# A change to a kernel

A Trainium2 kernel in raw Bass. Each change is traced through the code before it is run; then its result is given, and at the end why.

## The inputs

From the reference program:

~~~python
kernel_name = 'mk_hybrid_d1_jaxref_r8_27f811'
~~~

The reference program's inputs, by name, type and shape:

~~~text
L0_attn_a_x: float32 [8, 256, 128]
L0_attn_a_w_in_g: float32 [384, 128]
L0_attn_a_b_in_g: float32 [384]
L0_attn_a_w_out_g: float32 [128, 128]
L0_attn_a_b_out_g: float32 [128]
L0_attn_a_w_in_l: float32 [384, 128]
L0_attn_a_b_in_l: float32 [384]
L0_attn_a_w_out_l: float32 [128, 128]
L0_attn_a_b_out_l: float32 [128]
L0_attn_a_w_f: float32 [128, 256]
L0_attn_a_b_f: float32 [128]
L0_attn_b_w_qkv: float32 [128, 512]
L0_attn_b_b_qkv: float32 [512]
L0_attn_b_w_g: float32 [128, 256]
L0_attn_b_b_g: float32 [256]
L0_attn_b_w_p: float32 [256, 128]
L0_attn_b_b_p: float32 [128]
L0_ffn_cn_w1: float32 [128, 128]
L0_ffn_cn_b1: float32 [128]
L0_ffn_cn_w2: float32 [128, 64]
L0_ffn_cn_b2: float32 [64]
L0_ffn_cn_w3: float32 [64, 32]
L0_ffn_cn_b3: float32 [32]
L0_ffn_cn_w4: float32 [32, 1]
L0_ffn_cn_b4: float32 [1]
L0_ffn_gc_w1: float32 [128, 64]
L0_ffn_gc_b1: float32 [64]
L0_ffn_gc_w2: float32 [64, 32]
L0_ffn_gc_b2: float32 [32]
L0_ffn_gc_w3: float32 [32, 1]
L0_ffn_gc_b3: float32 [1]
L0_ffn_adaptive_range: float32 [1]
~~~

## The kernel

This version passes the check below. Parts that the changes do not touch are left out, as marked.

~~~python
from contextlib import ExitStack
import concourse.bass as bass
from concourse import mybir
F32 = mybir.dt.float32
F32R = mybir.dt.float32r
ALU = mybir.AluOpType
ACT = mybir.ActivationFunctionType
AX_X = mybir.AxisListType.X
P = 128
BATCH, SEQ, E = 8, 256, 128
TOK = BATCH * SEQ
TILES = TOK // P
UT = 512
UNITS = TOK // UT
TPU = UT // P
EPS = 1e-5
AH, AD = 16, 8
# ... lines 18 to 23 left out
    at, out = 0, {}
# ... lines 25 to 28 left out
W_ATT, W_ATT_N = columns([
    ("in_l", 3 * E), ("in_g", 3 * E), ("b_in_l", 2), ("b_in_g", 2),
    ("out_g", E), ("out_l", E), ("f_g", E), ("f_l", E), ("b_v_g", P), ("b_v_l", P), ("b_out_g", P), ("b_out_l", P), ("b_f", E)])
W_REST, W_REST_N = columns([
# ... lines 33 to 37 left out
CONST, CONST_N = columns([
    ("ident", P), ("cos_q", SEQ), ("sin_q", SEQ), ("cos_k", SEQ), ("sin_k", SEQ),
    ("heads", 2 * E), ("causal", P), ("mean", 32), ("spread", 4 * P), ("centre", P), ("sign", 1)])
class Chain:
    def __init__(self, eng, sem):
        self.eng, self.sem, self.n = eng, sem, 0
    def after(self, ins):
# ... lines 45 to 47 left out
def layernorm_buffers(nc, ctx):
    sb = lambda name, shape: ctx.enter_context(nc.sbuf_tensor(f"ln_{name}", shape, F32))
# ... lines 50 to 53 left out
class LayerNorm:
    def __init__(self, nc, ctx, mem, tag):
        def sem(name):
            return ctx.enter_context(nc.semaphore(f"{tag}_{name}"))
        self.nc, self.x_res, self.bank = nc, mem["x_res"], None
        self.ident = mem["const"][:, CONST["ident"][0]:CONST["ident"][0] + P]
        ln = mem["ln"]
        self.xn, self.xt, self.stats, self.mv = ln["xn"], ln["xt"], ln["stats"], ln["mv"]
        self.std, self.rstd, self.shift, self.eps = ln["std"], ln["rstd"], ln["shift"], ln["eps"]
# ... lines 63 to 65 left out
        self.xn_ready = sem("xn_ready")
        self.turned = sem("turned")
        self.xt_ready = sem("xt_ready")
    def statistics(self, chain, u):
        nc = self.nc
        for i in range(TPU * u, TPU * (u + 1)):
            last = nc.vector.bn_stats(self.stats[:, i, :], self.x_res[:, i, :])
        chain.after(last)
        for i in range(TPU * u, TPU * (u + 1)):
            last = nc.vector.bn_aggr(self.mv[:, i, :], self.stats[:, i, :])
        last.then_inc(self.var_ready, 1)
# ... lines 77 to 84 left out
    def normalise(self, act, u):
        act.wait_ge(self.rstd_ready, u + 1)
        for i in range(TPU * u, TPU * (u + 1)):
            self.nc.scalar.activation(self.xn[:, i, :], self.x_res[:, i, :], ACT.Identity,
                                      scale=self.rstd[:, i:i + 1], bias=self.shift[:, i:i + 1]
                                      ).then_inc(self.xn_ready, 1)
    def normalise_on_vector(self, dve, chain, u):
        nc = self.nc
        tiles = slice(TPU * u, TPU * (u + 1))
        dve.wait_ge(self.std_ready, u + 1)
        chain.after(nc.vector.reciprocal(self.rstd[:, tiles], self.std[:, tiles]))
        for i in range(TPU * u, TPU * (u + 1)):
            nc.vector.tensor_scalar(self.xn[:, i, :], self.x_res[:, i, :], self.mv[:, i, 0:1],
                                    self.rstd[:, i:i + 1], ALU.subtract, ALU.mult).then_inc(self.xn_ready, 1)
    def deviation(self, act, u):
        tiles = slice(TPU * u, TPU * (u + 1))
        act.wait_ge(self.var_ready, u + 1)
        self.nc.scalar.activation(self.std[:, tiles], self.mv[:, tiles, 1], ACT.Sqrt, bias=self.eps[:, 0:1]
                                  ).then_inc(self.std_ready, 1)
    def turn(self, pe, u):
        pe.wait_ge(self.xn_ready, TPU * (u + 1))
        for t in range(TPU):
            ins = pe.transpose(self.bank(u)[:, P * t:P * (t + 1)], self.xn[:, TPU * u + t, :], self.ident)
        ins.then_inc(self.turned, 1)
    def copy(self, act, u):
        act.wait_ge(self.turned, u + 1)
        self.nc.scalar.copy(self.xt[:, UT * u:UT * (u + 1)], self.bank(u)[:, :]).then_inc(self.xt_ready, 1)
# ... lines 112 to 114 left out
HALVES = 2 * BATCHES
HT = UT // 2
# ... lines 117 to 121 left out
def attention_events():
# ... lines 123 to 126 left out
    add = lambda v, c, *ev: more.setdefault((v, c), []).extend(ev)
# ... lines 128 to 143 left out
    ev = [("xt", 0)] + [("proj", 0, part) for part in "kqv"] + [("load", 0)]
    ev += [("proj", 1, part) for part in "kqv"] + [("load", 1), ("load", 2)]
    ev += maxima(0) + [("minus", 0), ("shift", 0)] + maxima(1) + [("minus", 1), ("shift", 1)]
    for v in range(HALVES):
        spread = maxima(v + 2) if v + 2 < HALVES else []
# ... lines 149 to 168 left out
    at = tail.index(("evac", HALVES - 1)) + 1
    ev += tail[:at] + early + tail[at:] + [("next_stats", last), ("next_norm", last), ("next_xt", last)]
    return ev, chunks, banks
def attention_stage(nc, mem, dram, x_in, ln, ln_next):
    events, chunks, banks = attention_events()
# ... lines 174 to 179 left out
        elif e[0] in ("xt", "proj", "max", "shift", "fuse", "next_xt"):
            keys.append(e)
    use = {key: n for n, key in enumerate(keys)}
    mine = [key for key in keys if key[0] not in ("xt", "next_xt")]
    filled = {key: n + 1 for n, key in enumerate(mine)}
    with ExitStack() as ctx:
        def sb(name, shape, dt=F32):
            return ctx.enter_context(nc.sbuf_tensor(name, shape, dt))
        def ps(name, shape):
            return ctx.enter_context(nc.psum_tensor(name, shape, F32))
        def sem(name):
            return ctx.enter_context(nc.semaphore(name))
        x_res, wa, const = mem["x_res"], mem["w_att"], mem["const"]
# ... lines 193 to 204 left out
        rec = sb("a_rec", [P, AH * UT // P])
# ... lines 206 to 208 left out
        bias = sb("a_bias", [P, E])
# ... lines 210 to 212 left out
        ln.bank = lambda u: work[use[("xt", u)] % 3]
        ln_next.bank = lambda u: work[use[("next_xt", u)] % 3]
        xt = ln.xt
# ... lines 216 to 243 left out
        block = ctx.enter_context(nc.Block())
# ... lines 245 to 265 left out
        def _(sp):
# ... lines 267 to 281 left out
            for e in events:
# ... lines 283 to 295 left out
                elif e[0] == "load":
                    v = e[1]
                    u, b = unit_of(v), v // 2 % 2
                    cols = slice(HT * b, HT * (b + 1))
# ... lines 300 to 317 left out
                elif e[0] == "shift":
                    v = e[1]
                    cols = slice(HT * (v // 2 % 2), HT * (v // 2 % 2 + 1))
# ... lines 321 to 331 left out
                elif e[0] == "o_load":
# ... lines 333 to 340 left out
                    for dst, at, n in ((o_val[0:96, :], 0, 24), (o_val[96:P, :], P * UT, 8)):
                        sp.dma_start(dst, bass.AP(o, at, [[32 * UT, AJ], [UT, n], [1, UT]])).then_inc(val_loaded, 16)
                elif e[0] == "r_store":
                    b = e[1]
                    sp.wait_ge(rec_ready, b + 1)
                    if b >= 1:
                        sp.wait_ge(rec_loaded, 16 * b)
                    sp.dma_start(dram["r"], rec[:, :]).then_inc(r_stored, 16)
                elif e[0] == "r_load":
                    b = e[1]
                    sp.wait_ge(r_stored, 16 * (b + 1))
# ... lines 352 to 354 left out
        def _(pool):
            nc.gpsimd.memset(ln.eps[:, :], EPS).then_inc(eps_set, 1)
            nc.gpsimd.memset(qbd[0][:, 2:4, :, :].bitcast(F32), 0.0).then_inc(zeroed, 1)
            nc.gpsimd.memset(qbd[1][:, :, :, :].bitcast(F32), 0.0).then_inc(zeroed, 1)
            for i in range(4):
                nc.gpsimd.memset(vx[i][:, :, :, :], 0.0).then_inc(pool_chain, 1)
                pool.wait_ge(pool_chain, 1 + i)
                for g in range(AG):
                    last = nc.gpsimd.memset(vx[i][:, :, 4 * g:4 * g + 4, 24 + g], 1.0)
                last.then_inc(zeroed, 1)
            for e in events:
                if e[0] == "biases":
                    pool.wait_ge(bias_ready, 1)
                    pool.wait_ge(ln.xn_ready, TILES)
                    for i in range(TILES):
                        ins = nc.gpsimd.tensor_tensor(x_res[:, i, :], x_res[:, i, :], bias[:, :], ALU.add)
                    ins.then_inc(bias_added, 1)
                elif e[0] == "scale":
                    b = e[1]
                    pool.wait_ge(val_loaded, 32 * (b + 1))
                    pool.wait_ge(rec_loaded, 16 * (b + 1))
                    if b >= 2:
                        pool.wait_ge(work_mm, filled[("fuse", b - 2)])
                    nc.gpsimd.tensor_tensor(o_nrm[b % 2][:, :], o_val[:, :], o_rec[:, :], ALU.mult
                                            ).then_inc(o_scaled, 1)
        @block.vector
        def _(dve):
            chain = Chain(dve, dve_chain)
# ... lines 383 to 388 left out
            for e in events:
# ... lines 390 to 396 left out
                elif e[0] == "proj" and e[2] != "v":
# ... lines 398 to 403 left out
                    nc.vector.scalar_tensor_tensor(
                        out=lo[k][:, :], in0=bank[:, :], scalar=wa[:, at:at + 1],
                        in1=hi[k][:, :].bitcast(F32), op0=ALU.add, op1=ALU.subtract).then_inc(lo_ready, 1)
                elif e[0] == "weights":
                    bank = in_bank(dve, ("bias",))
                    dve.wait_ge(w_out_loaded, 16)
                    nc.vector.tensor_tensor(bias[:, :], bank[:, 0:E], wa[:, col("b_f")], ALU.add).then_inc(bias_ready, 1)
# ... lines 411 to 427 left out
                elif e[0] == "r_store":
# ... lines 429 to 432 left out
                    nc.vector.reciprocal(rec[:, :], den[:, :]).then_inc(rec_ready, 1)
                elif e[0] == "fuse":
# ... lines 435 to 438 left out
                    nc.vector.tensor_tensor(xs, bank[:, 0:SEQ], xs, ALU.add).then_inc(x_done, 1)
        @block.scalar
        def _(act):
# ... lines 442 to 444 left out
            for e in events:
# ... lines 446 to 474 left out
                elif e[0] == "weights":
                    for n, k in enumerate("gl"):
                        bank = in_bank(act, ("w", k))
                        nc.scalar.copy(w_out[k][:, :], bank[:, 0:E]).then_inc(w_ready, 1)
                elif e[0] == "shift":
# ... lines 480 to 483 left out
                    nc.scalar.copy(mrow[:, :], bank[0:32, 0:HT]).then_inc(mrow_ready, 1)
                elif e[0] == "exp":
                    _, v, c, half = e
# ... lines 487 to 491 left out
                    nc.scalar.activation(probs[n % 4][:, 512 * half:512 * (half + 1)], st[m % 3][:, :],
                                         ACT.Exp, scale=A_SCALE).then_inc(probs_ready, 1)
# ... lines 494 to 502 left out
        def _(pe):
# ... lines 504 to 554 left out
            for e in events:
# ... lines 556 to 561 left out
                elif e[0] == "proj":
# ... lines 563 to 565 left out
                    pe.wait_ge(ln.xt_ready, u // 2 + 1)
# ... lines 567 to 589 left out
                elif e[0] == "max":
# ... lines 591 to 598 left out
                    own = slice(HT * b, HT * (b + 1)) if kind_of(u) == "g" else slice(at, at + P)
# ... lines 600 to 616 left out
                elif e[0] == "fuse":
                    b = e[1]
                    bank = fill(e)
                    pe.wait_ge(o_scaled, b + 1)
                    for t in range(2):
                        for i, k in enumerate(KINDS):
                            at = HT * i + P * t
                            ins = pe.matmul(bank[:, P * t:P * (t + 1)], o_nrm[b % 2][:, at:at + P],
                                            w_out[k][:, :], start=(i == 0), stop=(i == 1))
# ... lines 626 to 632 stand in the diff
        ev += [("q", c), ("q", d)] if m == 0 else []
# ... lines 634 to 643 stand in the diff
           ("poly", 1), ("alpha", 2), ("alpha", 3), ("add", 1), ("stats", 0), ("stats", 1),
# ... lines 645 to 652 stand in the diff
        done[e] = seen[e[0]]
    with ExitStack() as ctx:
        def sb(name, shape):
            return ctx.enter_context(nc.sbuf_tensor(f"{tag}_{name}", shape, F32))
        def ps(name, shape):
            return ctx.enter_context(nc.psum_tensor(f"{tag}_{name}", shape, F32))
        def sem(name):
            return ctx.enter_context(nc.semaphore(f"{tag}_{name}"))
        x_res, w, const = mem["x_res"], mem["w_rest"], mem["const"]
        wcol = lambda name: w[:, W_REST[name][0]:sum(W_REST[name])]
        sign = const[:, CONST["sign"][0]:CONST["sign"][0] + 1]
        each = lambda name, shape=(P, UT): [sb(f"{name}{t}", list(shape)) for t in range(UNITS)]
        t_sb, c_sb, q_sb, g1 = each("t"), each("c"), each("q"), each("g1")
        u_sb = [each(f"u{n}_") for n in range(CYCLES - 1)]
        xp = sb("xp", [P, TOK])
        g2 = [sb(f"g2{i}", [P, UT]) for i in range(PAIRS)]
        g3 = sb("gelu3", [P, UT])
        txn, axn = sb("txn", [P, TILES, E]), sb("axn", [P, TILES, E])
        c1s, c1m = sb("c1s", [P, E]), sb("c1m", [P, E])
        ctx_sum, gh1, gh2 = sb("ctx", [P, BATCH]), sb("gh1", [64, BATCH]), sb("gh2", [32, BATCH])
        tg, k0 = sb("tg", [P, BATCH]), sb("k0", [P, BATCH])
        k1, k7, hb4, hg3 = sb("k1", [P, 1]), sb("k7", [P, 1]), sb("hb4", [P, 1]), sb("hg3", [P, 1])
        zs = [sb(f"zs{i}", [P, CYCLES, 2 * TPU]) for i in range(PAIRS)]
        ts = [sb(f"ts{i}", [P, CYCLES, 2 * TPU]) for i in range(PAIRS)]
        ct = [sb(f"ct{i}", [P, CYCLES, 2 * TPU]) for i in range(PAIRS)]
        ab = [sb(f"ab{i}", [P, 6, 2 * TPU]) for i in range(PAIRS)]
        pa = [ps(f"pa{t}", [P, UT]) for t in range(UNITS)]
        p2 = [ps(f"p2{i}", [P, UT]) for i in range(PAIRS)]
# ... lines 681 to 686 stand in the diff
        xp_loaded = sem("xp_loaded")
        ctx_ready = sem("ctx_ready")
        glob_mm = sem("glob_mm")
        glob_act = sem("glob_act")
        k0_ready = sem("k0_ready")
        a_mm = sem("a_mm")
        acc_mm = sem("acc_mm")
        g1_ready = sem("g1_ready")
        l2_mm, l3_mm = sem("l2_mm"), sem("l3_mm")
        g2_ready, g3_ready = sem("g2_ready"), sem("g3_ready")
# ... lines 697 to 701 left out
        ab_ready = sem("ab_ready")
        axn_ready = sem("axn_ready")
        beta_added = sem("beta_added")
        x_done = sem("x_done")
        stored = sem("stored")
        dve_chain = sem("dve_chain")
# ... lines 708 to 716 stand in the diff
                    tiles = slice(TPU * u, TPU * (u + 1))
# ... lines 718 to 728 stand in the diff
            TS(c1s[:, :], wcol("c1p"), sign, None, ALU.mult)
# ... lines 730 to 747 stand in the diff
                    for b in range(2):
                        cols = slice(SEQ * b, SEQ * (b + 1))
                        ins = TS(c_sb[t][:, cols], t_sb[t][:, cols], k1[:, 0:1], k0[:, 2 * t + b:2 * t + b + 1],
                                 ALU.mult, ALU.add)
                    chain.after(ins)
                    moved = ln.xt[:, UT * t:UT * (t + 1)] if n == 0 else q_sb[t][:, :]
# ... lines 754 to 760 stand in the diff
                        op0=ALU.mult, op1=ALU.add))
                elif e[0] == "zcopy":
                    _, i, n = e
                    dve.wait_ge(zc_mm, done[("zc", i, n)])
                    for k, bank in enumerate((p2[i], p3[i])):
                        ins = nc.vector.tensor_copy(zs[i][:, n, TPU * k:TPU * (k + 1)], bank[:, 0:TPU])
                    ins.then_inc(zc_ready, 1)
                elif e[0] == "poly":
# ... lines 769 to 784 left out
                    TT(s[:, 5, :], s[:, 1, :], s[:, 0, :], ALU.add).then_inc(ab_ready, 1)
# ... lines 786 to 795 left out
                elif e[0] == "add":
# ... lines 797 to 799 left out
                    tiles = slice(TPU * u, TPU * (u + 1))
                    TT(x_res[:, tiles, :], x_res[:, tiles, :], axn[:, tiles, :], ALU.add).then_inc(x_done, 1)
                elif e[0] == "stats" and ln_next is not None:
                    dve.wait_ge(x_done, e[1] + 1)
                    ln_next.statistics(chain, e[1])
                elif e[0] == "norm" and ln_next is not None:
                    ln_next.reciprocals(dve, chain, e[1])
# ... lines 807 to 816 stand in the diff
                    else:
                        act.wait_ge(acc_mm, done[("acc", t, n - 1)])
                    gelu(g1[t][:, :], pa[t][:, :], wcol("b1")).then_inc(g1_ready, 1)
                elif e[0] == "g2":
                    _, i, n = e
                    act.wait_ge(l2_mm, done[("l2", i, n)])
                    gelu(g2[i][:, :], p2[i][:, :], wcol("b2")).then_inc(g2_ready, 1)
                elif e[0] == "g3":
                    _, i, n = e
                    act.wait_ge(l3_mm, done[("l3", i, n)])
# ... lines 827 to 842 stand in the diff
                    nc.scalar.activation(t_sb[t][:, :], pz(t)[:, :], ACT.Tanh, bias=hb4[:, 0:1], scale=0.5
                                         ).then_inc(t_ready, 1)
                elif e[0] == "tcol":
                    i = e[1]
                    act.wait_ge(zc_ready, done[("zcopy", i, CYCLES - 1)])
                    nc.scalar.activation(ts[i][:, :, :], zs[i][:, :, :], ACT.Tanh, bias=hb4[:, 0:1], scale=0.5
                                         ).then_inc(tcol_ready, 1)
                elif e[0] == "alpha":
                    u = e[1]
                    act.wait_ge(ab_ready, u // 2 + 1)
                    for k in range(TPU):
                        n, t = TPU * u + k, TPU * (u % 2) + k
                        ins = nc.scalar.activation(axn[:, n, :], ln.xn[:, n, :], ACT.Copy,
                                                   scale=ab[u // 2][:, 4, t:t + 1])
                    ins.then_inc(axn_ready, 1)
                elif e[0] == "norm" and ln_next is not None:
                    ln_next.deviation(act, e[1])
                    ln_next.normalise(act, e[1])
                elif e[0] == "xt" and ln_next is not None:
                    ln_next.copy(act, e[1])
        @block.tensor
        def _(pe):
            pe.wait_ge(mem["rest_loaded"], 32)
# ... lines 866 to 886 stand in the diff
                        pe.wait_ge(zc_ready, done[("zcopy", i, n - 1)])
                    for k in range(2):
                        pe.wait_ge(g1_ready, done[("g1", 2 * i + k, n)])
                        ins = pe.matmul(p2[i][64 * k:64 * k + 64, :], wcol("c2"), g1[2 * i + k][:, :],
                                        start=True, stop=True)
                    ins.then_inc(l2_mm, 1)
                elif e[0] == "l3":
# ... lines 894 to 900 stand in the diff
                    _, i, n = e
                    pe.wait_ge(g3_ready, done[("g3", i, n)])
                    for t in (2 * i, 2 * i + 1):
                        own = slice(32 * t, 32 * t + 32)
                        ins = pe.matmul(pz(t)[:, :], wcol("c4r")[own, P * (t % 2):P * (t % 2 + 1)], g3[own, :],
                                        start=True, stop=True)
                    ins.then_inc(z_mm, 1)
                elif e[0] == "zc":
                    _, i, n = e
                    pe.wait_ge(g3_ready, done[("g3", i, n)])
                    if n < CYCLES - 1:
                        pe.wait_ge(t_ready, max(done[("tanh", t, n)] for t in (2 * i, 2 * i + 1)))
                    for k in range(TPU):
                        for t in (2 * i, 2 * i + 1):
                            own = slice(32 * t, 32 * t + 32)
# ... lines 916 to 918 left out
                elif e[0] == "acc":
                    _, t, n = e
                    pe.wait_ge(small_ready, 1)
                    pe.wait_ge(g1_ready, done[("g1", t, n)])
                    pe.wait_ge(u_ready, done[("c", t, n)])
                    pe.matmul(pa[t][:, :], (c1s, c1m)[n][:, :], u_sb[n][t][:, :], start=False, stop=True,
                              skip_group_check=True).then_inc(acc_mm, 1)
                elif e[0] == "xt" and ln_next is not None:
                    u = e[1]
                    pe.wait_ge(g1_ready, done[("g1", u, CYCLES - 1)])
                    ln_next.turn(pe, u)
PROJ = ("q", "qs", "k", "ks", "v0", "v1", "g0", "g1")
HG = 2
ITEMS = [(pair, hg) for hg in range(HG) for pair in range(TPU // 2)]
RI = len(ITEMS)
def retention_events():
    ev = []
    for u in range(UNITS + 1):
        after = {}
# ... lines 938 to 943 stand in the diff
                if i + 1 < len(ITEMS):
                    ev.append(("s", u, i + 1))
                ev.append(("o", u, i))
                if ITEMS[i][0] == TPU // 2 - 1:
                    ev.append(("evac", u, ITEMS[i][1]))
                ev += after.get(i, [])
# ... lines 950 to 958 stand in the diff
        def ps(name, shape):
            return ctx.enter_context(nc.psum_tensor(f"r_{name}", shape, F32))
        def sem(name):
            return ctx.enter_context(nc.semaphore(f"r_{name}"))
        x_res, w, const = mem["x_res"], mem["w_rest"], mem["const"]
        wcol = lambda name: w[:, W_REST[name][0]:sum(W_REST[name])]
        ccol = lambda name: const[:, CONST[name][0]:sum(CONST[name])]
        def again(ap, n):
            return bass.AP(ap.tensor, ap.offset, [list(ap.ap[0]), [0, n], list(ap.ap[1])])
        rot = {k: sb(f"{k}r", [P, TOK]) for k in "qk"}
        turned = [[sb(f"{k}{i}", [P, UT]) for i in range(2)] for k in "qk"]
        parity = sb("parity", [P, 2])
# ... lines 971 to 984 stand in the diff
        events = retention_events()
        handed = {u - 2: u for u in HANDED}
        first = [("w_v",), ("b_v",)]
        for u in range(UNITS):
            first += [(k, u) for k in PROJ] + ([("xt", handed[u])] if u in handed else [])
# ... lines 990 to 1001 left out
        before, last_in = {}, {}
# ... lines 1003 to 1007 left out
        ln.bank = lambda u: wide[place[("xt", u)]]
        ln_next.bank = lambda u: wide[place[("next_xt", u)]]
# ... lines 1010 to 1031 left out
        block = ctx.enter_context(nc.Block())
# ... lines 1033 to 1035 left out
        def read(key):
# ... lines 1037 to 1044 left out
            if kind == "spread":
                return gated_ready, HG * u + key[2] + 1
            return {"xt": ln.xt_ready, "var": std_ready, "kt": ktok_ready, "u": kv_ready, "proj": x_done, "next_xt": ln_next.xt_ready}[kind], u + 1
        @block.gpsimd
        def _(pool):
            for u in range(UNITS):
                for n, k in enumerate("qk"):
                    pool.wait_ge(part_ready, 4 * u + 2 * n + 2)
                    nc.gpsimd.tensor_tensor(rot[k][:, UT * u:UT * (u + 1)], turned[n][0][:, :], turned[n][1][:, :],
                                            ALU.add).then_inc(rot_ready, 1)
            for i in range(TILES):
# ... lines 1056 to 1069 stand in the diff
            chain = Chain(dve, dve_chain)
            for u in HANDED:
                ln.reciprocals(dve, chain, u)
            by_head = ccol("heads").rearrange("p (a h v) -> p h a v", a=RH // 2, h=2)
            for h in range(2):
                nc.vector.tensor_reduce(parity[:, h:h + 1], by_head[:, h, :, 0], AX_X, ALU.add).then_inc(parity_ready, 1)
# ... lines 1076 to 1078 left out
            for u in range(UNITS):
                for n, k in enumerate("qk"):
                    if u > 0:
                        dve.wait_ge(rot_ready, 2 * (u - 1) + n + 1)
                    for i, (key, table) in enumerate([(k, "cos_" + k), (k + "s", "sin_" + k)]):
                        bank = in_bank(dve, (key, u))
                        nc.vector.scalar_tensor_tensor(
                            out=turned[n][i][:, :].rearrange("p (b t) -> p b t", b=2),
                            in0=bank[:, :].rearrange("p (b t) -> p b t", b=2), scalar=wcol("b" + key),
                            in1=again(ccol(table), 2), op0=ALU.add, op1=ALU.mult).then_inc(part_ready, 1)
                for half in range(2):
# ... lines 1090 to 1092 left out
                    nc.vector.tensor_tensor(val[:, i:i + 2, :], bank[:, :].rearrange("p (t v) -> p t v", t=2),
                                            again(b_v[:, :], 2), ALU.add).then_inc(val_ready, 1)
            for e in events:
                if e[0] == "u":
# ... lines 1097 to 1100 left out
                    nc.vector.tensor_tensor(kv[u % 2][:, :, :], bank[:, :].rearrange("p (t v) -> p t v", t=2),
                                            again(ccol("heads"), 2), ALU.mult).then_inc(kv_ready, 1)
                elif e[0] == "s":
# ... lines 1104 to 1108 left out
                    nc.vector.tensor_tensor(masked[n % 3][:, :, :, :, :].rearrange("p a t h i -> p (a t h) i"),
                                            s_bank[n % 2][:, :, :, :, :].rearrange("p a t h i -> p (a t h) i"),
                                            again(ccol("causal"), 8), ALU.mult).then_inc(masked_ready, 1)
                elif e[0] == "rec":
                    u = e[1]
                    dve.wait_ge(std_ready, u + 1)
                    if u > 0:
                        dve.wait_ge(work_mm, filled[("spread", u - 1, HG - 1)])
                    nc.vector.reciprocal(rec[:, :], std[:, :]).then_inc(rec_ready, 1)
                elif e[0] == "spread":
                    u = e[1]
                    in_bank(dve, e + (HG - 1,))
                    for hg in range(HG):
                        bank = wide[place[e + (hg,)]]
                        dve.wait_ge(swish_ready, HG * u + hg + 1)
                        nc.vector.tensor_tensor(gated[hg][:, :], bank[:, :], gated[hg][:, :], ALU.mult
                                                ).then_inc(gated_ready, 1)
                elif e[0] == "proj":
# ... lines 1127 to 1130 left out
                    nc.vector.tensor_tensor(xs, bank[:, :], xs, ALU.add).then_inc(x_done, 1)
# ... lines 1132 to 1136 left out
        def _(act):
            for u in HANDED:
                ln.deviation(act, u)
            for u in HANDED:
                ln.normalise(act, u)
            act.wait_ge(parity_ready, 2)
            for u in range(UNITS):
                cols = slice(UT * u, UT * (u + 1))
                act.wait_ge(rot_ready, 2 * u + 1)
                for h in range(2):
                    nc.scalar.activation(qbd[:, h, cols], rot["q"][:, cols], ACT.Identity, scale=parity[:, h:h + 1]
                                         ).then_inc(qbd_ready, 1)
# ... lines 1149 to 1155 stand in the diff
            for e in events:
                if e[0] == "kt":
                    bank = in_bank(act, e)
                    if e[1] >= 2:
                        act.wait_ge(work_mm, filled[("u", e[1] - 2)])
                    nc.scalar.copy(ktok[e[1] % 2][:, :, :].rearrange("p a b -> p (a b)"), bank[:, 0:2 * P]
                                   ).then_inc(ktok_ready, 1)
                elif e[0] == "evac":
                    _, u, hg = e
                    n = HG * u + hg
                    act.wait_ge(o_mm, RI * u + (TPU // 2) * (hg + 1))
                    if u > 0:
                        act.wait_ge(swish_ready, n - 1)
                        act.wait_ge(work_mm, filled[("var", u - 1)])
                    nc.scalar.activation(sq[hg][:, :], o_bank[hg][:, :], ACT.Square).then_inc(sq_ready, 1)
                    nc.scalar.copy(o_sb[hg][:, :], o_bank[hg][:, :]).then_inc(o_ready, 1)
                elif e[0] == "var":
                    u = e[1]
                    bank = in_bank(act, e)
                    if u > 0:
                        act.wait_ge(rec_ready, u)
                    nc.scalar.activation(std[:, :], bank[:, 0:SEQ], ACT.Sqrt, bias=ln.eps[:, 0:1]).then_inc(std_ready, 1)
                elif e[0] == "next_xt":
                    ln_next.deviation(act, e[1])
                    ln_next.copy(act, e[1])
        @block.tensor
        def _(pe):
# ... lines 1183 to 1192 left out
            for u in range(UNITS):
                cols = slice(UT * u, UT * (u + 1))
                pe.wait_ge(ln.xt_ready, u + 1)
                for k in ("q", "qs", "k", "ks"):
                    pe.matmul(fill((k, u))[:, :], wcol(k), ln.xt[:, cols], start=True, stop=True).then_inc(work_mm, 1)
# ... lines 1198 to 1211 left out
            for e in events:
# ... lines 1213 to 1220 left out
                elif e[0] == "s":
# ... lines 1222 to 1225 left out
                    if n == 0:
                        pe.wait_ge(part_ready, 4 * UNITS)
                        pe.wait_ge(val_ready, 2 * UNITS)
                        pe.wait_ge(gate_ready, HG * UNITS)
# ... lines 1230 to 1248 left out
                elif e[0] == "o":
                    _, u, i = e
                    n, (pair, hg) = RI * u + i, ITEMS[i]
                    if pair == 0 and u > 0:
                        pe.wait_ge(o_ready, HG * (u - 1) + hg + 1)
# ... lines 1254 to 1266 left out
                elif e[0] == "var":
                    u = e[1]
                    bank = fill(e)
                    pe.wait_ge(sq_ready, HG * (u + 1))
# ... lines 1271 to 1276 left out
                elif e[0] == "spread":
# ... lines 1278 to 1280 left out
                    for b in range(2):
                        for hg in range(HG):
                            own = slice(64 * hg, 64 * hg + 64)
# ... lines 1284 to 1288 left out
                elif e[0] == "proj":
                    u = e[1]
                    bank = fill(e)
                    pe.wait_ge(gated_ready, HG * (u + 1))
# ... lines 1293 to 1300 left out
def build(nc, ins, out):
    parts = nc.dram_tensor("scratch_parts", (2, 2, AH * 32, UT), F32, kind="Internal").ap()
# ... lines 1303 to 1306 left out
    with ExitStack() as ctx:
        mem = {
            "x_res": ctx.enter_context(nc.sbuf_tensor("x_res", [P, TILES, E], F32)),
            "w_att": ctx.enter_context(nc.sbuf_tensor("w_att", [P, W_ATT_N], F32)),
            "w_rest": ctx.enter_context(nc.sbuf_tensor("w_rest", [P, W_REST_N], F32)),
            "const": ctx.enter_context(nc.sbuf_tensor("const", [P, CONST_N], F32)),
            "rest_loaded": ctx.enter_context(nc.semaphore("rest_loaded")),
        }
        mem["ln"] = layernorm_buffers(nc, ctx)
# ... lines 1316 to 1323 stand in the diff
    aux[:, 0, 0:2] = 1.0
    window = np.arange(UT) % P // WIN
    for bit in range(3):
        on = (window >> bit & 1).astype(np.float32)
        aux[0, 1, 2 + 2 * bit], aux[0, 1, 3 + 2 * bit] = on, 1 - on
        aux[0, 0, 2 + 2 * bit], aux[0, 0, 3 + 2 * bit] = -FAR * (1 - on), -FAR * on
    f32 = np.float32
    pos = np.arange(SEQ, dtype=f32)
    half = E // 2
    scale_vec = (np.arange(0, E, 2, dtype=f32) + f32(0.4 * E)) / f32(1.4 * E)
    scale = scale_vec[None, :].astype(np.float64) ** (pos[:, None].astype(np.float64) / 512.0)
# ... lines 1335 to 1345 left out
    const = np.zeros((P, CONST_N), np.float32)
    def put(name, a):
        at, n = CONST[name]
# ... lines 1349 to 1367 left out
        at, n = spec[name]
# ... lines 1369 to 1371 left out
def kernel(**inputs):
# ... lines 1373 to 1379 left out
    spread = lambda v: np.broadcast_to(v[None, :], (P, v.shape[0]))
# ... lines 1381 to 1390 left out
    turn = (np.arange(E) + 64) % E
# ... lines 1392 to 1397 left out
    for half in range(2):
# ... lines 1399 to 1405 left out
        "gb1": a["f_gc_b1"][:, None], "gb2": a["f_gc_b2"][:, None], "gb3": tile(a["f_gc_b3"], P),
# ... lines 1407 to 1410 left out
    aux, const = _constants()
    nc = _bacc.Bacc("TRN2", target_bir_lowering=False, num_devices=1)
    arrays = {"x": a["a_x"].reshape(TOK, E), "w_att": att, "w_rest": rest, "aux": aux, "const": const}
    ins = {n: nc.dram_tensor("in_" + n, v.shape, F32, kind="ExternalInput").ap() for n, v in arrays.items()}
# ... lines 1415 to 1418 left out
~~~

## The check

Each version is built for the chip and then run in the instruction-level simulator with its race detector on. The run must end, and the outputs must be finite and agree with the reference within bounds. A version can fail by a data race, a semaphore race, a deadlock, NaN or inf, wrong values, a read of memory that it has not written, or a refusal by the build. The simulator fills memory that was never written with NaN and refuses most reads of bytes that still belong to an earlier tile.

## Change 1, to the kernel above

~~~diff
--- before.py
+++ after.py
@@ -626,7 +626,7 @@
                     ins.then_inc(work_mm, 1)
 CYCLES, PAIRS = 3, UNITS // 2
 HANDED = (2, 3)
-def coupled_events(retention_follows):
+def coupled_events(retention_follows, late):
     def slot(i, n, k, m):
         c, d = 2 * k, 2 * k + 1
         ev = [("tanh", c, m), ("tanh", d, m), ("l2", i, n), ("zc", k, m), ("c", c, m), ("c", d, m), ("zcopy", k, m)]
@@ -634,10 +634,22 @@
         ev += [("g2", i, n), ("l3", i, n), ("acc", c, m), ("acc", d, m), ("g3", i, n), ("g1", c, m + 1)]
         ev += [("z", i, n) if n < CYCLES - 1 else ("zc", i, n), ("g1", d, m + 1)]
         return ev
-    ev = [("a", 0), ("a", 1), ("g1", 0, 0), ("g1", 1, 0), ("ctx",), ("l2", 0, 0), ("a", 2), ("glob", 0), ("g2", 0, 0),
-          ("l3", 0, 0), ("glob", 1), ("a", 3), ("glob", 2), ("g3", 0, 0), ("g1", 2, 0), ("z", 0, 0), ("g1", 3, 0)]
-    for n in range(CYCLES - 1):
-        ev += slot(1, n, 0, n) + [("twist",)] * (n == 0) + slot(0, n + 1, 1, n)
+    globs = lambda i, *steps: [("glob", i, n) for n in steps]
+    if late:
+        ev = [("r_rec",), ("r_dev", 2), ("a", 0), ("a", 1), ("g1", 0, 0), ("r_swish",), ("r_norm", 2), ("g1", 1, 0), ("r_spread",),
+              ("r_turn", 2), ("r_gated",), ("l2", 0, 0), ("ctx", 0), ("r_proj",), ("g2", 0, 0), *globs(0, 0), ("l3", 0, 0), ("a", 2),
+              *globs(0, 1), ("g1", 2, 0), ("g3", 0, 0), ("z", 0, 0), *globs(0, 2), ("r_stats",), ("r_dev", 3), ("r_norm", 3),
+              ("tanh", 0, 0), ("tanh", 1, 0), ("r_turn", 3), ("a", 3), ("g1", 3, 0), ("zc", 0, 0), ("c", 0, 0), ("ctx", 1), ("c", 1, 0),
+              ("zcopy", 0, 0), *globs(1, 0), ("l2", 1, 0), *globs(1, 1, 2)]
+        done = {e for e in ev}
+        ev += [e for e in slot(1, 0, 0, 0) if e not in done]
+    else:
+        ev = [("a", 0), ("a", 1), ("g1", 0, 0), ("g1", 1, 0), ("ctx", 0), ("ctx", 1), ("l2", 0, 0), ("a", 2), *globs(0, 0), *globs(1, 0),
+              ("g2", 0, 0), ("l3", 0, 0), *globs(0, 1), *globs(1, 1), ("a", 3), *globs(0, 2), *globs(1, 2), ("g3", 0, 0), ("g1", 2, 0),
+              ("z", 0, 0), ("g1", 3, 0)] + slot(1, 0, 0, 0)
+    ev += [("twist",)] + slot(0, 1, 1, 0)
+    for n in range(1, CYCLES - 1):
+        ev += slot(1, n, 0, n) + slot(0, n + 1, 1, n)
     last = CYCLES - 1
     ev += [("zcopy", 0, last), ("l2", 1, last), ("tcol", 0), ("poly", 0), ("g2", 1, last), ("l3", 1, last), ("alpha", 0),
            ("beta", 0), ("g3", 1, last), ("zc", 1, last), ("alpha", 1), ("add", 0), ("beta", 1), ("zcopy", 1, last), ("tcol", 1),
@@ -645,8 +657,8 @@
            ("beta", 2), ("norm", 0), ("add", 2), ("beta", 3), ("norm", 1), ("add", 3), ("xt", 0), ("xt", 1),
            ("stats", 2), ("stats", 3)]
     return ev + [(kind, u) for kind in ("norm", "xt") for u in HANDED if not retention_follows]
-def coupled_stage(nc, mem, tag, out, ln, ln_next):
-    events = coupled_events(ln_next is not None)
+def coupled_stage(nc, mem, tag, out, ln, ln_next, late=None):
+    events = coupled_events(ln_next is not None, late is not None)
     done, seen = {}, {}
     for e in events:
         seen[e[0]] = seen.get(e[0], 0) + 1
@@ -681,6 +693,15 @@
         p3 = [ps(f"p3{i}", [P, UT]) for i in range(PAIRS)]
         pz = lambda t: (p2, p3)[t % 2][t // 2]
         pg = p3[1]
+        span = UT * UNITS // PAIRS
+        per = BATCH // PAIRS
+        if late is not None:
+            ln.bank = lambda u: p2[1]
+            r_rec_ready, r_swish_ready, r_gated_ready, r_x_done = (
+                sem(n) for n in ("r_rec_ready", "r_swish_ready", "r_gated_ready", "r_x_done"))
+            r_spread_mm, r_proj_mm = sem("r_spread_mm"), sem("r_proj_mm")
+            spread_bank = [pa[2], p2[1]]
+            x_last = x_res[:, TILES - TPU:TILES, :].rearrange("p i e -> p (i e)")
         if ln_next is not None:
             ln_next.bank = lambda u: pa[u]
         small_ready = sem("small_ready")
@@ -708,9 +729,12 @@
         block = ctx.enter_context(nc.Block())
         @block.sync
         def _(sp):
-            for half in range(2):
-                sp.dma_start(xp[64 * half:64 * half + 64, :], ln.xt[64 - 64 * half:128 - 64 * half, :]
-                             ).then_inc(xp_loaded, 16)
+            for i in range(PAIRS):
+                sp.wait_ge(ln.xt_ready, 2 * i + 2)
+                cols = slice(span * i, span * (i + 1))
+                for half in range(2):
+                    sp.dma_start(xp[64 * half:64 * half + 64, cols], ln.xt[64 - 64 * half:128 - 64 * half, cols]
+                                 ).then_inc(xp_loaded, 16)
             if out is not None:
                 for u in range(UNITS):
                     sp.wait_ge(x_done, u + 1)
@@ -718,11 +742,19 @@
                     sp.dma_start(out.rearrange("(i p) e -> p i e", p=P)[:, tiles, :], x_res[:, tiles, :]
                                  ).then_inc(stored, 16)
                 sp.wait_ge(stored, 16 * UNITS)
-            sp.wait_ge(xp_loaded, 32)
+            sp.wait_ge(xp_loaded, 32 * PAIRS)
+        if late is not None:
+            @block.gpsimd
+            def _(pool):
+                for hg in range(2):
+                    nc.gpsimd.tensor_tensor(late["gated"][hg][:, :], late["o"][hg][:, :], late["gate"][:, hg, :], ALU.mult
+                                            ).then_inc(r_swish_ready, 1)
         @block.vector
         def _(dve):
             chain = Chain(dve, dve_chain)
             TT, TS = nc.vector.tensor_tensor, nc.vector.tensor_scalar
+            if late is not None:
+                nc.vector.reciprocal(late["rec"][:, :], late["std"][:, :]).then_inc(r_rec_ready, 1)
             dve.wait_ge(mem["rest_loaded"], 32)
             for dst, src, by in ((k1, "range", 0.3), (k7, "range", 0.7), (hb4, "b4", 0.5), (hg3, "gb3", 0.5)):
                 TS(dst[:, :], wcol(src), by, None, ALU.mult)
@@ -730,18 +762,36 @@
             TS(c1m[:, :], wcol("c1"), sign, -1.0, ALU.mult, ALU.mult).then_inc(small_ready, 1)
             for e in events:
                 if e[0] == "ctx":
-                    nc.vector.tensor_reduce(ctx_sum[:, :], ln.xt[:, :].rearrange("p (b t) -> p b t", b=BATCH), AX_X, ALU.add
+                    i = e[1]
+                    dve.wait_ge(ln.xt_ready, 2 * i + 2)
+                    nc.vector.tensor_reduce(ctx_sum[:, per * i:per * (i + 1)],
+                                            ln.xt[:, span * i:span * (i + 1)].rearrange("p (b t) -> p b t", b=per), AX_X, ALU.add
                                             ).then_inc(ctx_ready, 1)
+                elif e[0] == "r_norm":
+                    ln.normalise_on_vector(dve, chain, e[1])
+                elif e[0] == "r_gated":
+                    dve.wait_ge(r_spread_mm, 1)
+                    for hg in range(2):
+                        dve.wait_ge(r_swish_ready, hg + 1)
+                        TT(late["gated"][hg][:, :], spread_bank[hg][:, :], late["gated"][hg][:, :], ALU.mult).then_inc(r_gated_ready, 1)
+                elif e[0] == "r_stats":
+                    dve.wait_ge(r_proj_mm, 1)
+                    TT(x_last, pa[3][:, :], x_last, ALU.add).then_inc(r_x_done, 1)
+                    dve.wait_ge(r_x_done, 1)
+                    ln.statistics(chain, UNITS - 1)
                 elif e[0] == "twist":
+                    dve.wait_ge(ln.xn_ready, TILES)
                     for block_out, (block_in, by) in enumerate([(2, 1.0), (3, -1.0), (0, -1.0), (1, 1.0)]):
                         ins = TS(txn[:, :, 32 * block_out:32 * block_out + 32],
                                  ln.xn[:, :, 32 * block_in:32 * block_in + 32], by, None, ALU.mult)
                     ins.then_inc(txn_ready, 1)
-                elif e == ("c", 0, 0):
+                elif e[0] == "c" and e[1] % 2 == 0 and e[2] == 0:
+                    i = e[1] // 2
+                    own = slice(per * i, per * (i + 1))
                     dve.wait_ge(small_ready, 1)
-                    dve.wait_ge(glob_act, 3)
-                    TS(k0[:, :], tg[:, :], k7[:, 0:1], 0.1, ALU.mult, ALU.add).then_inc(k0_ready, 1)
-                    dve.wait_ge(k0_ready, 1)
+                    dve.wait_ge(glob_act, 3 * i + 3)
+                    TS(k0[:, own], tg[:, own], k7[:, 0:1], 0.1, ALU.mult, ALU.add).then_inc(k0_ready, 1)
+                    dve.wait_ge(k0_ready, i + 1)
                 if e[0] == "c":
                     _, t, n = e
                     dve.wait_ge(t_ready, done[("tanh", t, n)])
@@ -754,7 +804,7 @@
                     TT(u_sb[n][t][:, :], c_sb[t][:, :], moved, ALU.mult).then_inc(u_ready, 1)
                 elif e[0] == "q":
                     t = e[1]
-                    dve.wait_ge(xp_loaded, 32)
+                    dve.wait_ge(xp_loaded, 32 * (t // 2 + 1))
                     dve.wait_ge(u_ready, done[("c", t, 0)])
                     chain.after(nc.vector.scalar_tensor_tensor(
                         out=q_sb[t][:, :], in0=u_sb[0][t][:, :], scalar=sign, in1=xp[:, UT * t:UT * (t + 1)],
@@ -807,10 +857,13 @@
         @block.scalar
         def _(act):
             act.wait_ge(mem["rest_loaded"], 32)
-            act.wait_ge(small_ready, 1)
             gelu = lambda dst, src, bias, scale=1.0: nc.scalar.activation(dst, src, ACT.Gelu, bias=bias, scale=scale)
             for e in events:
-                if e[0] == "g1":
+                if e[0] == "r_dev":
+                    ln.deviation(act, e[1])
+                elif e[0] == "r_turn":
+                    ln.copy(act, e[1])
+                elif e[0] == "g1":
                     _, t, n = e
                     if n == 0:
                         act.wait_ge(a_mm, t + 1)
@@ -827,16 +880,19 @@
                     half = slice(64 * i, 64 * i + 64)
                     gelu(g3[half, :], p3[i][half, :], wcol("b3")[half]).then_inc(g3_ready, 1)
                 elif e[0] == "glob":
-                    act.wait_ge(glob_mm, e[1] + 1)
-                    if e[1] == 0:
-                        gelu(gh1[:, :], pg[0:64, 0:BATCH], wcol("gb1")[0:64], 1.0 / SEQ).then_inc(glob_act, 1)
-                    elif e[1] == 1:
-                        gelu(gh2[:, :], pg[0:32, BATCH:2 * BATCH], wcol("gb2")[0:32]).then_inc(glob_act, 1)
+                    _, i, n = e
+                    own, at = slice(per * i, per * (i + 1)), slice(BATCH * n + per * i, BATCH * n + per * (i + 1))
+                    act.wait_ge(glob_mm, done[e])
+                    if n == 0:
+                        gelu(gh1[:, own], pg[0:64, at], wcol("gb1")[0:64], 1.0 / SEQ).then_inc(glob_act, 1)
+                    elif n == 1:
+                        gelu(gh2[:, own], pg[0:32, at], wcol("gb2")[0:32]).then_inc(glob_act, 1)
                     else:
-                        nc.scalar.activation(tg[:, :], pg[:, 2 * BATCH:3 * BATCH], ACT.Tanh, bias=hg3[:, 0:1],
-                                             scale=0.5).then_inc(glob_act, 1)
+                        act.wait_ge(small_ready, 1)
+                        nc.scalar.activation(tg[:, own], pg[:, at], ACT.Tanh, bias=hg3[:, 0:1], scale=0.5).then_inc(glob_act, 1)
                 elif e[0] == "tanh":
                     _, t, n = e
+                    act.wait_ge(small_ready, 1)
                     act.wait_ge(z_mm, done[("z", t // 2, n)])
                     if n > 0:
                         act.wait_ge(u_ready, done[("c", t, n - 1)])
@@ -866,21 +922,46 @@
             for e in events:
                 if e[0] == "a":
                     t = e[1]
+                    pe.wait_ge(ln.xt_ready, t + 1)
+                    if late is not None and t == 2:
+                        pe.wait_ge(r_gated_ready, 1)
+                    if late is not None and t == 3:
+                        pe.wait_ge(r_x_done, 1)
                     pe.matmul(pa[t][:, :], wcol("c1"), ln.xt[:, UT * t:UT * (t + 1)], start=True, stop=True
                               ).then_inc(a_mm, 1)
                 elif e[0] == "glob":
-                    if e[1] == 0:
-                        pe.wait_ge(ctx_ready, 1)
-                        pe.matmul(pg[0:64, 0:BATCH], wcol("g1"), ctx_sum[:, :], start=True, stop=True
-                                  ).then_inc(glob_mm, 1)
-                    elif e[1] == 1:
-                        pe.wait_ge(glob_act, 1)
-                        pe.matmul(pg[0:32, BATCH:2 * BATCH], wcol("g2")[0:64], gh1[:, :], start=True, stop=True
-                                  ).then_inc(glob_mm, 1)
+                    _, i, n = e
+                    own, at = slice(per * i, per * (i + 1)), slice(BATCH * n + per * i, BATCH * n + per * (i + 1))
+                    if n == 0:
+                        pe.wait_ge(ctx_ready, i + 1)
+                        pe.matmul(pg[0:64, at], wcol("g1"), ctx_sum[:, own], start=True, stop=True).then_inc(glob_mm, 1)
+                    elif n == 1:
+                        pe.wait_ge(glob_act, done[("glob", i, 0)])
+                        pe.matmul(pg[0:32, at], wcol("g2")[0:64], gh1[:, own], start=True, stop=True).then_inc(glob_mm, 1)
                     else:
-                        pe.wait_ge(glob_act, 2)
-                        pe.matmul(pg[:, 2 * BATCH:3 * BATCH], wcol("g3r")[0:32], gh2[:, :], start=True, stop=True
-                                  ).then_inc(glob_mm, 1)
+                        pe.wait_ge(glob_act, done[("glob", i, 1)])
+                        pe.matmul(pg[:, at], wcol("g3r")[0:32], gh2[:, own], start=True, stop=True).then_inc(glob_mm, 1)
+                elif e[0] == "r_spread":
+                    pe.wait_ge(r_rec_ready, 1)
+                    pe.wait_ge(ln.xt_ready, 2)
+                    for b in range(2):
+                        for hg in range(2):
+                            own = slice(64 * hg, 64 * hg + 64)
+                            at = CONST["spread"][0] + P * (2 * hg + b)
+                            ins = pe.matmul(spread_bank[hg][:, SEQ * b:SEQ * (b + 1)], const[own, at:at + P], late["rec"][own, :],
+                                            start=True, stop=True)
+                    ins.then_inc(r_spread_mm, 1)
+                elif e[0] == "r_proj":
+                    pe.wait_ge(r_gated_ready, 2)
+                    for t in range(TPU):
+                        for hg in range(2):
+                            ins = pe.matmul(pa[3][:, P * t:P * (t + 1)], late["gated"][hg][:, P * t:P * (t + 1)],
+                                            wcol(f"p{hg}"), start=(hg == 0), stop=(hg == 1))
+                    ins.then_inc(r_proj_mm, 1)
+                elif e[0] == "r_turn":
+                    if e[1] == 2:
+                        pe.wait_ge(r_gated_ready, 2)
+                    ln.turn(pe, e[1])
                 elif e[0] == "l2":
                     _, i, n = e
                     if n > 0:
@@ -894,7 +975,7 @@
                     _, i, n = e
                     pe.wait_ge(g2_ready, done[("g2", i, n)])
                     if (i, n) == (1, 0):
-                        pe.wait_ge(glob_act, 3)
+                        pe.wait_ge(glob_act, 3 * PAIRS)
                     pe.matmul(p3[i][64 * i:64 * i + 64, :], wcol("c3"), g2[i][:, :], start=True, stop=True
                               ).then_inc(l3_mm, 1)
                 elif e[0] == "z":
@@ -938,6 +1019,8 @@
         if u > 0:
             after = {0: [("var", u - 1)], 1: [("rec", u - 1)] + [("next_xt", u - 2)] * (u > 1),
                      2: [("spread", u - 1)], 3: [("proj", u - 1)]}
+        if u == UNITS:
+            after = {0: after[0]}
         if u < UNITS:
             ev += [("kt", u), ("s", u, 0), ("u", u)]
             for i in range(len(ITEMS)):
@@ -950,9 +1033,12 @@
         else:
             for i in sorted(after):
                 ev += after[i]
-    ev.append(("next_xt", UNITS - 1))
     return ev
-def retention_stage(nc, mem, ln, ln_next):
+def late_buffers(nc, ctx):
+    sb = lambda name, shape: ctx.enter_context(nc.sbuf_tensor(f"late_{name}", shape, F32))
+    return {"std": sb("std", [P, SEQ]), "rec": sb("rec", [P, SEQ]), "gate": sb("gate", [P, HG, UT]),
+            "o": [sb(f"o{i}", [P, UT]) for i in range(HG)], "gated": [sb(f"gated{i}", [P, UT]) for i in range(HG)]}
+def retention_stage(nc, mem, ln, ln_next, late):
     with ExitStack() as ctx:
         def sb(name, shape):
             return ctx.enter_context(nc.sbuf_tensor(f"r_{name}", shape, F32))
@@ -971,14 +1057,14 @@
         qbd = sb("qbd", [P, 2, TOK])
         w_v, b_v = sb("w_v", [P, 2 * E]), sb("b_v", [P, 2 * E])
         val = sb("val", [P, TILES, 2 * E])
-        gate = sb("gate", [P, HG, TOK])
+        gate = sb("gate", [P, HG, TOK - UT])
         ktok = [sb(f"ktok{i}", [P, 2, P]) for i in range(2)]
         kv = [sb(f"kv{i}", [P, 2, 2 * E]) for i in range(2)]
         masked = [sb(f"masked{i}", [P, 2, 2, 2, P]) for i in range(3)]
-        o_sb = [sb(f"o{i}", [P, UT]) for i in range(HG)]
+        o_sb = late["o"]
         sq = [sb(f"sq{i}", [P, UT]) for i in range(HG)]
-        std, rec = sb("sd", [P, SEQ]), sb("rec", [P, SEQ])
-        gated = [sb(f"gated{i}", [P, UT]) for i in range(HG)]
+        std, rec, gated = late["std"], late["rec"], late["gated"]
+        gate_of = lambda u, hg: late["gate"][:, hg, :] if u == UNITS - 1 else gate[:, hg, UT * u:UT * (u + 1)]
         s_bank = [ps(f"s{i}", [P, 2, 2, 2, P]) for i in range(2)]
         o_bank = [ps(f"ob{i}", [P, 512]) for i in range(HG)]
         work = [ps(f"work{i}", [P, 512]) for i in range(2)]
@@ -1056,14 +1142,14 @@
                 ins = nc.gpsimd.tensor_tensor(x_res[:, i, :], x_res[:, i, :], wcol("b_p"), ALU.add)
             ins.then_inc(bias_added, 1)
             for e in events:
-                if e[0] == "evac":
+                if e[0] == "evac" and e[1] < UNITS - 1:
                     _, u, hg = e
                     n = HG * u + hg + 1
                     pool.wait_ge(o_ready, n)
                     pool.wait_ge(gate_ready, n)
                     if u > 0:
                         pool.wait_ge(work_mm, filled[("proj", u - 1)])
-                    nc.gpsimd.tensor_tensor(gated[hg][:, :], o_sb[hg][:, :], gate[:, hg, UT * u:UT * (u + 1)],
+                    nc.gpsimd.tensor_tensor(gated[hg][:, :], o_sb[hg][:, :], gate_of(u, hg),
                                             ALU.mult).then_inc(swish_ready, 1)
         @block.vector
         def _(dve):
@@ -1149,7 +1235,7 @@
                 for hg in range(HG):
                     bank = in_bank(act, (f"g{hg}", u))
                     at = W_REST["bg"][0] + hg
-                    nc.scalar.activation(gate[:, hg, UT * u:UT * (u + 1)], bank[:, :], ACT.Silu, bias=w[:, at:at + 1]
+                    nc.scalar.activation(gate_of(u, hg), bank[:, :], ACT.Silu, bias=w[:, at:at + 1]
                                          ).then_inc(gate_ready, 1)
                 if u in handed:
                     ln.copy(act, handed[u])
@@ -1316,8 +1402,10 @@
         ln = [LayerNorm(nc, ctx, mem, f"ln{i}") for i in range(4)]
         attention_stage(nc, mem, dram, ins["x"], ln[0], ln[1])
         coupled_stage(nc, mem, "f0", None, ln[1], ln[2])
-        retention_stage(nc, mem, ln[2], ln[3])
-        coupled_stage(nc, mem, "f1", out, ln[3], None)
+        with ExitStack() as held:
+            late = late_buffers(nc, held)
+            retention_stage(nc, mem, ln[2], ln[3], late)
+            coupled_stage(nc, mem, "f1", out, ln[3], None, late)
 def _constants():
     import numpy as np
     aux = np.zeros((2, 2, 8, UT), np.float32)
~~~

### Trace

1. The hunks in order.
 - `coupled_events` gains `late`. `glob` becomes `("glob", i, n)` and `ctx` becomes `("ctx", i)`. There is one order for `late` and one for the other case.
 - `coupled_stage` gains `late`, `span` = 512·4/2 = 1024, `per` = 4, six r_ semaphores, `spread_bank` = pa[2], p2[1], and `ln.bank` = p2[1].
 - SP: `xp` is loaded in two column halves, 32 counts each.
 - Pool: new swish into `late["gated"]`.
 - DVE: new reciprocal, half `ctx` reductions, r_norm, r_gated, r_stats, an `xn_ready` wait in twist, and `k0` by halves behind `glob_act`.
 - DVE `q`: waits `32 * (t // 2 + 1)`.
 - ACT: r_dev, r_turn, `glob` on column halves, and `small_ready` moved to its users.
 - PE: `xt_ready` waits, `glob` halves, r_spread, r_proj, r_turn; `l3` waits 6.
 - Retention: the tail after var(3) is dropped, and its buffers are moved to `late_buffers`; `gate` is shortened.
 - `build`: passes `late` to retention and to f1 only, so f0 runs with `late=None`.

2. The event order in f0 comes first, as f0 runs before f1. The list is a0, a1, g1(0,0), g1(1,0), ctx0, ctx1, l2(0,0), a2, glob(0,0), glob(1,0), g2(0,0), l3(0,0), glob(0,1), glob(1,1), a3, glob(0,2), glob(1,2), g3, g1(2,0), z(0,0), g1(3,0), then slot(1,0,0,0). `done[e] = seen[e[0]]` counts per kind, so the values are (0,0)=1, (1,0)=2, (0,1)=3, (1,1)=4, (0,2)=5, (1,2)=6.

3. `glob_act` is incremented by ACT once per glob, in that order, and `tg[:, own]` is written only when n == 2. So `tg[:, 0:4]` is written by the fifth increment and `tg[:, 4:8]` by the sixth. In `late` order the globs are 00, 01, 02, 10, 11, 12, so there `tg[:, 0:4]` is the third and `tg[:, 4:8]` the sixth.

4. Who reads `tg`? DVE at c(0,0) has `i = 0`, does `dve.wait_ge(glob_act, 3 * i + 3)`, that is 3, and then `TS(k0[:, own], tg[:, own], ...)` on columns 0:4. In f1 three increments include glob(0,2), which is right. In f0 value 3 means glob(0,1) has ended: gh2[:, 0:4] exists and tg[:, 0:4] does not yet.

5. Could another wait hold DVE back in f0? Its events before c(0,0) are ctx 0 and ctx 1 (waits on `xt_ready` 2 and 4), after the small setup with `small_ready`. twist comes after the slot. The `t_ready` wait of c(0,0) stands in the `if e[0] == "c"` after the TS. Nothing else precedes the read. ACT still has glob(1,1), and must then wait for PE's glob(0,2) matmul, before it writes tg. That matmul itself waits `glob_act >= done[("glob", 0, 1)]` = 3, the same value that releases DVE. The read and the ACT write of `tg[:, 0:4]` are therefore unordered, and in practice the read runs first. For i = 1 the wait is 6, which is right.

6. A second question on f0 is the bank of `pg = p3[1]`. PE issues glob(0,0) into pg[0:64, 0:4] and then glob(1,0) into pg[0:64, 4:8] behind `ctx_ready >= 2` only. ACT's `gelu(gh1[:, own], pg[0:64, at], ...)` starts at `glob_mm >= 1`. No wait keeps PE's second write off while ACT reads the same bank and quadrants. The Trainium skill's PSUM page says that any two engines on one bank and 32-partition quadrant at once collide, disjoint columns included. Likewise PE's glob(0,1), released at glob_act 1, can write while ACT reads glob(1,0). The old chain waited for each ACT read before the next matmul. This is a second unordered pair, though it depends on timing.

7. ACT's `glob` waits are `glob_mm >= done[e]`, and PE posts in the same order, so gh1 and gh2 halves are written before use: PE's glob(1,1) waits done(1,0)=2 and glob(1,2) waits done(1,1)=4.

8. `xp`: half 0 needs columns 0:1024 and xt_ready 2, half 1 needs 4. `q` for t=0,1 waits 32. Could the second pair of DMAs fill that count? SP waits only for `xt_ready` 4 before it issues them, and in f0 that is already met if attention finished all copies, so four DMAs of 16 share one semaphore. The count 32 can then be reached with mixed parts of different DMAs, and the DMA page warns of this. This is another hazard, of the semaphore kind, but q(0) sits in the slot with m=0 behind tanh, l2 and c. The DVE's tg read comes earlier.

9. The late path: banks. r_spread writes pa[2] and p2[1]; r_gated reads them; PE's r_turn 2 waits `r_gated_ready` 2; a(2) waits 1 and `xt_ready` 3, which orders copy(2)'s read of p2[1] before r_turn 3. a(3) waits `xt_ready` 4 and `r_x_done` 1, so l2(1,0) into p2[1] follows copy(3), and pa[3] is free. These close.

10. The late path: progress. statistics(2) would come with proj(2) in retention, on lines partly left out. r_dev 2 waits `var_ready` 3, r_norm 2 gives xn_ready 12, r_turn 2 gives turned 3, r_stats calls `ln.statistics(chain, UNITS - 1)` for var_ready 4, and r_norm 3 gives 16. No cycle is visible. The first reads of late std, o and gate rest on the end of the retention block, whose handling is not printed.

11. Space: late adds 1+1+4+4+4 = 14 KiB. In f1 the printed buffers near 80 KiB beside the residents leave room as far as the sizes are printed. New Pool operands are all SBUF, and every TT with PSUM has one PSUM input.

12. Weighing: the `glob_act >= 3` wait in f0 lets DVE read tg columns 0:4 before ACT's fifth glob writes them, on every schedule. Stale or NaN contents could also show as G or E, but the unordered pair is what a race detector meets, and the PSUM pair of step 6 is of the same kind and earlier in the stage. The xp semaphore matter follows later. The forecast is a data race in f0.

Verdict before the run: it fails with a data race (chance of passing: 3 in 100).

### Result

The version failed with a data race.

~~~text
PsumBankConflict: PSUM bank conflict (core 0): Activation READ(f0_p31) and the earlier PE WRITE(f0_p31) both use PSUM bank 7, partitions 0-31, and nothing orders them: the earlier instruction is PE instruction #1373 and engine Activation is only synchronized with PE instructions through #1372.
Prior Instruction I-4531 :  PE Matmult wait:S[f0_ctx_ready]>=2 out=[dt.float32@f0_p31_set+4:[[512, 64], [1, 4]]] in=[dt.float32@f0_ctx_set+4:[[8, 128], [1, 4]], dt.float32@w_rest_set+645:[[2542, 128], [1, 64]]] start_tensor_calc=True stop_tensor_calc=True tile_size=(128, 64) tile_position=(0, 0)  update:S[f0_glob_mm]++1
Current Instruction I-4388 : ACT Activation wait:S[f0_glob_mm]>=1 out=[dt.float32@f0_gh1_set:[[8, 64], [1, 4]]] in=[dt.float32@f0_p31_set:[[512, 64], [1, 4]], dt.float32@w_rest_set+869:[[2542, 64], [1, 1]], 0.00390625, 0] func=ActivationFunctionType.Gelu  update:S[f0_glob_act]++1
~~~

## Trying a fix

Step 6 found this pair: PE #1373 writes `pg` columns 4:8 after `ctx_ready` 2, while the gelu reads columns 0:4 after `glob_mm` 1. Each PE `glob` must wait for all earlier ACT reads. Steps 4-5 and 8 need the `tg` wait and `xp_loaded` order mended.

~~~diff
--- before.py
+++ after.py
@@ -732,4 +732,6 @@
             for i in range(PAIRS):
                 sp.wait_ge(ln.xt_ready, 2 * i + 2)
+                if i > 0:
+                    sp.wait_ge(xp_loaded, 32 * i)
                 cols = slice(span * i, span * (i + 1))
                 for half in range(2):
@@ -790,5 +792,5 @@
                     own = slice(per * i, per * (i + 1))
                     dve.wait_ge(small_ready, 1)
-                    dve.wait_ge(glob_act, 3 * i + 3)
+                    dve.wait_ge(glob_act, done[("glob", i, 2)])
                     TS(k0[:, own], tg[:, own], k7[:, 0:1], 0.1, ALU.mult, ALU.add).then_inc(k0_ready, 1)
                     dve.wait_ge(k0_ready, i + 1)
@@ -933,4 +935,6 @@
                     _, i, n = e
                     own, at = slice(per * i, per * (i + 1)), slice(BATCH * n + per * i, BATCH * n + per * (i + 1))
+                    if done[e] > 1:
+                        pe.wait_ge(glob_act, done[e] - 1)
                     if n == 0:
                         pe.wait_ge(ctx_ready, i + 1)
~~~

Every `glob` matmul now follows the ACT reads of all earlier ones, in both orders, and those reads stand earlier in the event list, so no cycle arises. In f0 the `tg` read waits for 5 and 6, in f1 for 3 and 6. The second `xp` pair starts after count 32. The late path in f1 has not yet run and rests partly on left-out lines, which is the main remaining risk. Chance of passing: 77 in 100.

The patched version passed the check.

The run confirms that the three waits together pass; none was tested alone, and the patched version was not run on a chip. The `glob` and `tg` waits cure their faults. The run does not show whether the `xp_loaded` wait was needed by the check, but it closes step 8's mixed counts. Given up in f0 is the overlap of the two `glob` chains, and in both stages that of the two `xp` pairs.

## Why change 1 failed

The deciding rule, in the message and in the Trainium skill's PSUM page, is that two engines may not touch one bank and 32-partition quadrant at once, disjoint columns included. On a chip an overlap raises `PSUM_COLLISION` and mostly gives the reader wrong data, so the version can go wrong on a chip, depending on timing.

The kernel before the change ran a single chain: each later `glob` matmul waited for `glob_act` of the one before.

The trace in hindsight. The forecast of a data race was right. Step 6 found the reported pair, though step 12 ranked the `tg` read first.

Step 6 is false in "Likewise PE's glob(0,1) ... can write while ACT reads glob(1,0)": PE's l3(0,0) comes first and waits for `g2_ready`, and ACT runs g2(0,0) after glob(1,0). The further bank pairs in f0 are glob(1,1) against the read of glob(0,1), glob(0,2), which waits only for `glob_act` 3, against the read of glob(1,1), and glob(1,2) against that of glob(0,2). The wait for `done[e] - 1` in the patched version orders these too.

Step 12 is false in "on every schedule": nothing orders the `tg` accesses, so either may come first.

The `tg` fault and step 8's shared `xp_loaded` are not what the failing run reported. Both rest on the code: 3 is met by glob(0,1), not by glob(0,2), and the second pair's increments are ordered neither after the wait for 32 nor after the increments it counts. Step 10 rested partly on left-out lines.

To carry over. When a chain of small matmuls in one PSUM bank is split into two interleaved chains, check each matmul against the other chain's pending reads by bank and quadrant, and recompute every count on the shared semaphore for each event order.
